# A change to a kernel

A Trainium2 kernel in raw Bass. Each change is traced through the code before it is run; then its result is given, and at the end why.

## The inputs

From the reference program:

~~~python
kernel_name = 'mk_hybrid_d1_jaxref_r8_26ca5f'
~~~

The reference program's inputs, by name, type and shape:

~~~text
L0_attn_a_x: float32 [16, 256, 128]
L0_attn_a_log_A_real: float32 [128, 64]
L0_attn_a_A_imag: float32 [128, 64]
L0_attn_a_C_re: float32 [128, 64]
L0_attn_a_C_im: float32 [128, 64]
L0_attn_a_log_dt: float32 [128]
L0_attn_a_D: float32 [128]
L0_attn_a_ln_w: float32 [128]
L0_attn_a_ln_b: float32 [128]
L0_attn_b_Wqkv: float32 [128, 384]
L0_attn_b_Wout: float32 [128, 128]
L0_ffn_gate_w: float32 [128, 8]
L0_ffn_gate_b: float32 [8]
L0_ffn_w1: float32 [8, 128, 512]
L0_ffn_b1: float32 [8, 512]
L0_ffn_w2: float32 [8, 512, 128]
L0_ffn_b2: float32 [8, 128]
L0_ffn_ws1: float32 [128, 512]
L0_ffn_bs1: float32 [512]
L0_ffn_ws2: float32 [512, 128]
L0_ffn_bs2: float32 [128]
~~~

## The kernel

This version passes the check below. Parts that the changes do not touch are left out, as marked.

~~~python
from contextlib import ExitStack
import numpy as np
import concourse.bass as bass
from concourse import mybir
ALU = mybir.AluOpType
ACT = mybir.ActivationFunctionType
AX = mybir.AxisListType
F32 = mybir.dt.float32
F16 = mybir.dt.float16
BF16 = mybir.dt.bfloat16
I32 = mybir.dt.int32
P = 128
D = 128
NB, SEQ = 16, 256
NT = NB * SEQ // P
TPB = SEQ // P
BANK = 512
EPS = 1e-5
NM = 64
LF = 16
NFFT = 2 * SEQ
NFT = NFFT // P
CB = BANK // D
NCG = NB // CB
ROUND = 12582912.0
TWO_PI_HI = 6.28125
TWO_PI_LO = 2 * np.pi - TWO_PI_HI
TURN = 6.283185
NE, HID = 8, 512
NX = NE + 1
MT = HID // P
GT = BANK // P
NG = NT // GT
WS = 1024.0
UN = 8
TS = 2 * P
SLOTS = 2 * NT * P // TS + NE
ROW = 2 * D + 2
NH, HD = 16, 8
GH, HG = 4, 4
WQ = 64.0
LOGIT = WQ * WQ * HD ** 0.5
LOWEST = -3.0e38
ARENA = 22 * 1024 + 512
class Bag:
    pass
def norm_statistics(dve, link, stats, m):
    me, mo = stats[:, :, 1], stats[:, :, 4]
    se, so = stats[:, :, 2], stats[:, :, 5]
    dve.tensor_tensor(m.a, me, mo, ALU.add)
    dve.tensor_tensor(m.d, me, mo, ALU.subtract)
    link(dve.tensor_tensor(m.s, se, so, ALU.add))
    dve.tensor_scalar(m.mean, m.a, 0.5, None, ALU.mult)
    dve.tensor_tensor(m.q, m.d, m.d, ALU.mult)
    link(dve.tensor_scalar(m.s, m.s, 1.0 / D, EPS, ALU.mult, ALU.add))
    return dve.scalar_tensor_tensor(m.vareps, m.q, 0.25, m.s, ALU.mult, ALU.add)
def rows_of(buffer, first, last):
    m = Bag()
    m.a, m.d, m.s, m.q, m.mean, m.vareps, m.rstd, m.nmr = (buffer[:, i, first:last] for i in range(8))
    return m
def stage_semaphores(nc, ctx, prefix):
    taken = []
    def sem(name):
        taken.append(nc.alloc_semaphore(name=prefix + name))
        return taken[-1]
    def clear():
        nc.clear_and_free_semaphores(taken)
        nc.all_engine_barrier()
    ctx.callback(clear)
    return sem
def weight_jobs(t):
    jobs = []
    for e in range(NX):
        jobs.append((t.dram["w1"][e], t.W1H[:, e, :], t.W1L[:, e, :], HID, WS))
        jobs.append((t.dram["w2"][e].rearrange("(m p) d -> p m d", p=P), t.W2H[:, e], t.W2L[:, e], HID, WS))
    jobs.append((t.dram["gate_w"], t.GWH, t.GWL, NE, WS))
    for k in range(2):
        s = slice(HG * k, HG * k + HG)
        jobs.append((t.dram["w_qk"][:, s, :], t.QKWH[:, s, :], t.QKWL[:, s, :], HG * P, WQ))
    jobs.append((t.dram["w_vo"], t.VOWH, t.VOWL, 2 * D, WQ))
    return jobs
def conv_stage(nc, t):
    with ExitStack() as ctx:
# ... lines 84 to 86 left out
        def carve(*shape):
            n = int(np.prod(shape))
            v = scratch[:, at[0]:at[0] + n]
            at[0] += n
            if len(shape) == 2:
                v = v.rearrange("p (a b) -> p a b", b=shape[1])
            if len(shape) == 3:
                v = v.rearrange("p (a b c) -> p a b c", b=shape[1], c=shape[2])
            return v
        FW = carve(TPB, NFFT)
        IV = carve(NFT, SEQ)
        PRM = carve(6, D)
        WLN = carve(2, D)
        OFF = carve(4)
        DCOL = carve(1)
        KEEP = carve(2)
        TMP = carve(24, D)
# ... lines 104 to 106 left out
        KCH = carve(SEQ)
        KLAG = carve(TPB, D)
        SPK = carve(4, 2, D)
        WHOLEB = t.XN[:, 0:LF, :]
        KDIG = PHR
        M4 = [v.rearrange("p a h -> p (a h)").rearrange("p (k n) -> p k n", n=BANK) for v in (KQ, PHR)]
        YS = scratch[:, mag_at:mag_at + 2 * NFT * BANK].rearrange("p (k n) -> p k n", n=BANK)
        RN = SINB.rearrange("p a h -> p (a h)").rearrange("p (k n) -> p k n", n=BANK)
        XN = t.XN
        ps = t.psum
# ... lines 117 to 131 left out
        NS = len(t.STG)
# ... lines 133 to 135 left out
        def staged(i):
            v = t.STG[i % NS][:, 0:jobs[i][3]]
            return v.rearrange("p (m d) -> p m d", d=D) if len(jobs[i][1].shape) == 3 else v
        EARLY = NS
# ... lines 140 to 142 left out
        C_RE, C_IM, LAR, AIM, LDT, DT = 2, 3, 0, 1, 4, 5
# ... lines 144 to 150 left out
            def load(i):
                if i >= NS:
                    sp.wait_ge(low, i - NS + 1)
                sp.dma_start(staged(i), jobs[i][0]).then_inc(job_in[i % NS], 16)
# ... lines 155 to 169 left out
            def link(ins):
                link.n += 1
                ins.then_inc(pool_step, 1)
                pool.wait_ge(pool_step, link.n)
# ... lines 174 to 198 left out
            def sums(g, k):
                pool.wait_ge(prod_ready, 2 * g + k + 1)
                if g >= 2:
                    pool.wait_ge(inv_mm, 2 * (g - 1))
                ys = YS[:, NFT * (g % 2) + k, :]
                yi = YS[:, NFT * (g % 2) + 2 + k, :]
                nc.gpsimd.tensor_tensor(ys, M4[k][:, 0, :], M4[k][:, 1, :], ALU.subtract)
                nc.gpsimd.tensor_tensor(yi, M4[k][:, 2, :], M4[k][:, 3, :], ALU.add).then_inc(ys_ready, 1)
            def root(g):
                s = slice(8 * g, 8 * g + 8)
                pool.wait_ge(r_var, g + 1)
                nc.gpsimd.tensor_tensor(m.rstd[:, s], m.vareps[:, s], t.MHALF[:, 0:8], ALU.pow).then_inc(r_rstd, 1)
            def finish(g):
                for tt in range(TPB if g < NCG - 1 else 1):
                    pool.wait_ge(scaled, 2 * g + tt + 1)
                    rn = RN[:, 2 * (g % 2) + tt, :].rearrange("p (b h) -> p b h", h=D)
                    res = t.RES[:, 2 * CB * g + tt:2 * CB * (g + 1):2, :]
                    link(nc.gpsimd.tensor_tensor(rn, rn, WLN[:, 1:2, :].broadcast_to([P, CB, D]), ALU.add))
                    nc.gpsimd.tensor_tensor(res, res, rn, ALU.add).then_inc(res_ready, 1)
# ... lines 218 to 254 left out
            def split_high(portion):
                for i in portion:
                    act.wait_ge(job_in[i % NS], 16 * (i // NS + 1))
                    nc.scalar.activation(jobs[i][1], staged(i), ACT.Copy, scale=jobs[i][4]).then_inc(high, 1)
# ... lines 259 to 264 left out
            def normalise(g):
                act.wait_ge(x_nmr, g + 1)
                for i in range(TPB * CB * g, TPB * CB * (g + 1)):
                    ins = nc.scalar.activation(XN[:, i, :], t.RES[:, i, :], ACT.Identity,
                                               bias=m.nmr[:, i:i + 1], scale=m.rstd[:, i:i + 1])
                ins.then_inc(xn_ready, 1)
# ... lines 271 to 296 left out
            def forward(g, k):
                n = 2 * g + k
                if n >= 2:
                    pe.wait_ge(prod_ready, n - 1)
                for i, ft in enumerate((k, 2 + k)):
                    for st in range(TPB):
                        ins = pe.matmul(ps[2 * (n % 2) + i], FW[:, st, P * ft:P * ft + P],
                                        XN[:, 2 * CB * g + st:2 * CB * (g + 1):2, :], start=(st == 0), stop=(st == TPB - 1))
                ins.then_inc(fwd_mm, 1)
            def inverse(g):
                pe.wait_ge(ys_ready, 2 * g + 2)
                for tt in range(TPB):
                    if g >= 2:
                        pe.wait_ge(rn_ready, 2 * (g - 2) + tt + 1)
                    for ft in range(NFT):
                        ins = pe.matmul(ps[6 - 2 * (g % 2) + tt], IV[:, ft, P * tt:P * tt + P], YS[:, NFT * (g % 2) + ft, :],
                                        start=(ft == 0), stop=(ft == NFT - 1))
                    ins.then_inc(inv_mm, 1)
# ... lines 315 to 348 left out
        def _(dve):
            def link(ins):
                link.n += 1
                ins.then_inc(dve_step, 1)
                dve.wait_ge(dve_step, link.n)
            link.n = 0
            tt_, ts, stt = dve.tensor_tensor, dve.tensor_scalar, dve.scalar_tensor_tensor
            def turn_rest(phase, whole):
                link(ts(whole, phase, ROUND, -ROUND, ALU.add, ALU.add))
                return tt_(phase, phase, whole, ALU.subtract)
            EA, DTC = PRM[:, LAR, :], PRM[:, DT, :]
            AR, R1, R16, E1R, SN = (TMP[:, i, :] for i in (0, 1, 2, 3, 4))
            CS = TMP[:, 5, :]
# ... lines 362 to 384 left out
            CRE, CIM, AIMC = PRM[:, C_RE, :], PRM[:, C_IM, :], PRM[:, AIM, :]
            dve.wait_ge(mags, 1)
            dve.wait_ge(sines, 2)
            EXD = MAG2[:, 1, :]
# ... lines 389 to 416 left out
            def x_statistics(g):
                tiles = slice(TPB * CB * g, TPB * CB * (g + 1))
                for i in range(tiles.start, tiles.stop):
                    ins = dve.bn_stats(t.STATS[:, i, :], t.RES[:, i, :])
                link(ins)
                norm_statistics(dve, link, t.STATS[:, tiles, :], rows_of(t.NRM, tiles.start, tiles.stop)).then_inc(x_var, 1)
            def x_offsets(g):
                m = rows_of(t.NRM, TPB * CB * g, TPB * CB * (g + 1))
                dve.wait_ge(x_rstd, g + 1)
                stt(m.nmr, m.mean, -1.0, m.rstd, ALU.mult, ALU.mult).then_inc(x_nmr, 1)
            def split_low(portion):
                for i in portion:
                    dve.wait_ge(high, i + 1)
                    stt(jobs[i][2], staged(i), jobs[i][4], jobs[i][1], ALU.mult, ALU.subtract).then_inc(low, 1)
# ... lines 431 to 449 left out
            FA, FB, FD = SPK[:, 0], SPK[:, 1], SPK[:, 2]
# ... lines 451 to 456 left out
            def wide(f):
                return f.rearrange("p (o h) -> p o h", o=1).broadcast_to([P, CB, D])
            def products(g, k):
                n = 2 * g + k
                dve.wait_ge(fwd_mm, n + 1)
                if n >= 2:
                    dve.wait_ge(ys_ready, n - 1)
                re = ps[2 * (n % 2)].rearrange("p (b h) -> p b h", h=D)
                im = ps[2 * (n % 2) + 1].rearrange("p (b h) -> p b h", h=D)
                out = M4[k].rearrange("p k (b h) -> p k b h", h=D)
                tt_(out[:, 0], re, wide(FA[:, k, :]), ALU.mult)
                tt_(out[:, 1], im, wide(FB[:, k, :]), ALU.mult)
                tt_(out[:, 2], re, wide(FB[:, k, :]), ALU.mult)
                tt_(out[:, 3], im, wide(FD[:, k, :]), ALU.mult).then_inc(prod_ready, 1)
            def statistics(g):
                for tt in range(TPB):
                    dve.wait_ge(inv_mm, 2 * g + tt + 1)
                    for b in range(CB):
                        ins = dve.bn_stats(t.STATS[:, 4 * tt + b, :], ps[6 - 2 * (g % 2) + tt][:, D * b:D * b + D])
                link(ins)
                mg = rows_of(t.NRM, NT + 8 * g, NT + 8 * g + 8)
                norm_statistics(dve, link, t.STATS[:, 0:8, :], mg).then_inc(r_var, 1)
                dve.wait_ge(r_rstd, g + 1)
                stt(mg.nmr, mg.mean, -1.0, mg.rstd, ALU.mult, ALU.mult).then_inc(r_nmr, 1)
            def scale(g):
                for tt in range(TPB):
                    dve.wait_ge(rn_ready, 2 * g + tt + 1)
                    rn = RN[:, 2 * (g % 2) + tt, :].rearrange("p (b h) -> p b h", h=D)
                    tt_(rn, rn, WLN[:, 0:1, :].broadcast_to([P, CB, D]), ALU.mult).then_inc(scaled, 1)
            def residual_statistics(g):
                dve.wait_ge(res_ready, 2 * g + 2 if g < NCG - 1 else 2 * g + 1)
                for i in range(TPB * CB * g, TPB * CB * (g + 1)):
                    dve.bn_stats(t.RSTATS[:, i, :], t.RES[:, i, :])
# ... lines 490 to 510 left out
CHUNK = 2 * GT
# ... lines 512 to 515 left out
    part = Bag()
    part.low = low
    def tiles(c):
        return slice(CHUNK * c, CHUNK * c + CHUNK)
    def gpsimd(pool):
        pool.wait_ge(var, 1)
        for c in range(NT // CHUNK):
            s = tiles(c)
            nc.gpsimd.tensor_tensor(m.rstd[:, s], m.vareps[:, s], t.MHALF[:, s], ALU.pow).then_inc(rstd, 1)
    def tensor(pe):
        for g in range(NG):
            c = g // 2
            pe.wait_ge(xn[c % 2], 2 * (c // 2) + g % 2 + 1)
            if g >= 4:
                pe.wait_ge(low, g - 3)
            for j in range(GT):
                ins = pe.transpose(t.psum[g % 4][:, P * j:P * j + P], t.XN[:, GT * g + j, :], t.ID)
            ins.then_inc(turned, 1)
# ... lines 534 to 547 left out
        def link(ins):
            link.n += 1
            ins.then_inc(dve_step, 1)
            dve.wait_ge(dve_step, link.n)
# ... lines 552 to 567 left out
    part.gpsimd, part.tensor, part.scalar, part.vector = gpsimd, tensor, scalar, vector
    return part
def shared_stage(nc, t, tag):
    with ExitStack() as ctx:
# ... lines 572 to 577 left out
        sent, second = [sem(f"sent{i}") for i in range(2)], sem("second")
        HF = t.arena[:, 0:2 * MT * BANK].rearrange("p (s m n) -> p s m n", m=MT, n=BANK)
        H16 = t.arena[:, 2 * MT * BANK:4 * MT * BANK].bitcast(F16).rearrange("p (s k m n) -> p s k m n", s=2, k=2, m=MT)
        e = NE
        BIAS = t.B1[:, e, :]
        ROWI = t.ROWS.bitcast(I32)
# ... lines 584 to 586 left out
        INC, POS, TEMP = (at[:, i * n:(i + 1) * n].rearrange("p (e t) -> p e t", t=NT) for i in range(5, 8))
        ONE = at[:, 8 * n:9 * n]
        CHOSEN = at[:, 9 * n:9 * n + n // 2].bitcast(F16).rearrange("p (e t) -> p e t", t=NT)
        S = at[:, 10 * n:10 * n + 8 * NT].rearrange("p (k t) -> p k t", t=NT)
        M1, M2, MV, GAP, DEN, PK = (S[:, i, :] for i in range(6))
        E8 = at[:, 11 * n:11 * n + 8 * NE].rearrange("p (k e) -> p k e", e=NE)
        LASTS, COUNT, TILES, UPTO, SHIFT = (E8[:, i, :] for i in range(5))
        CMP = at[0:1, 12 * n:12 * n + SLOTS * NE].rearrange("p (s e) -> p s e", e=NE)
        EIDF = at[0:1, 12 * n + SLOTS * NE:12 * n + SLOTS * (NE + 1)]
        block = ctx.enter_context(nc.Block())
        def wide(v):
            return v.rearrange("p (t o) -> p t o", o=1).broadcast_to([P, NT, NE])
        HALVES = [slice(NT // 2 * h, NT // 2 * (h + 1)) for h in range(2)]
        @block.gpsimd
        def _(pool):
# ... lines 602 to 609 left out
            for k in range(2):
                pool.wait_ge(placed, k + 1)
                for h, s in enumerate(HALVES):
                    if k == 1:
                        pool.wait_ge(sent[h], 16 * NT // 2)
                        nc.gpsimd.iota(ROWI[:, s, ROW // 2 - 1], pattern=[[P, NT // 2]], base=NT * P + NT // 2 * P * h,
                                       channel_multiplier=1).then_inc(second, 1)
                        pool.wait_ge(second, h + 1)
                    for i in range(NT // 2 * h, NT // 2 * (h + 1)):
                        nc.gpsimd.indirect_dma_start(xs, bass.IndirectOffsetOnAxis(ap=t.PLACE[:, k, i:i + 1], axis=0),
# ... lines 620 to 623 left out
        def _(pe):
# ... lines 625 to 634 left out
            def up(g):
                for m in range(MT):
                    pe.wait_ge(hidden, MT * g + m + 1)
                    ms, xs = slice(P * m, P * m + P), slice(BANK * g, BANK * (g + 1))
                    pe.matmul(t.psum[m], t.W1H[:, e, ms], t.XTH[:, xs], start=True, stop=False)
                    pe.matmul(t.psum[m], t.W1H[:, e, ms], t.XTL[:, xs], start=False, stop=False)
                    pe.matmul(t.psum[m], t.W1L[:, e, ms], t.XTH[:, xs], start=False, stop=True).then_inc(up_mm, 1)
            def down(g):
                pe.wait_ge(split, g + 3)
                pe.wait_ge(merged, g + 1)
                for j in range(GT):
                    out = t.psum[4 + g % 2][:, D * j:D * j + D]
                    pe.matmul(out, t.ONES16[0:2, :], t.B2P[0:2, e, :], start=True, stop=False)
                    for m in range(MT):
                        js = slice(P * j, P * j + P)
                        hh, hl = H16[:, g % 2, 0, m, js], H16[:, g % 2, 1, m, js]
                        pe.matmul(out, hh, t.W2H[:, e, m, :], start=False, stop=False)
                        pe.matmul(out, hh, t.W2L[:, e, m, :], start=False, stop=False)
# ... lines 653 to 678 left out
            def link(ins):
                link.n += 1
                ins.then_inc(dve_step, 1)
                dve.wait_ge(dve_step, link.n)
# ... lines 683 to 685 left out
            def first_of_largest(out, logits, largest):
                link(dve.tensor_reduce(largest, logits, AX.X, ALU.max))
                link(tt(EQ, logits, wide(largest), ALU.is_equal))
                link(tt(V, EQ, rank, ALU.mult))
                link(dve.tensor_reduce(MV, V, AX.X, ALU.max))
                link(tt(out, V, wide(MV), ALU.is_equal))
# ... lines 692 to 741 left out
            def split_step(g):
                dve.wait_ge(down_mm, g + 1)
                dve.wait_ge(hidden, MT * g + 2 * MT)
                dve.tensor_copy(H16[:, g % 2, 0], HF[:, g % 2]).then_inc(high, 1)
                dve.wait_ge(high, g + 1)
                dve.tensor_tensor(H16[:, g % 2, 1], HF[:, g % 2], H16[:, g % 2, 0], ALU.subtract).then_inc(split, 1)
            def merge_step(g):
                dve.wait_ge(down_mm, g + 3)
                res = t.RES[:, GT * g:GT * g + GT, :]
                stt(res, t.psum[4 + g % 2].rearrange("p (j d) -> p j d", d=D), 1.0 / WS, res, ALU.mult, ALU.add).then_inc(merged, 1)
# ... lines 752 to 756 left out
def routed_stage(nc, t, tag, store=None):
    with ExitStack() as ctx:
        sem = stage_semaphores(nc, ctx, f"s{tag}_")
        at = [0]
        def carve(dt, *shape):
            n = int(np.prod(shape))
            words = n if dt == F32 else n // 2
            v = t.arena[:, at[0]:at[0] + words]
            at[0] += words
            v = v if dt == F32 else v.bitcast(dt)
            names = "abcde"[:len(shape)]
            if len(shape) > 1:
                v = v.rearrange(f"p ({' '.join(names)}) -> p {' '.join(names)}", **dict(zip(names, shape)))
            return v
        NHALF = TS // P
        CT = 8
        SLOT = [carve(F16, NHALF, ROW) for _ in range(UN)]
        XST = [carve(F16, 2, TS) for _ in range(2)]
        HF = [carve(F32, MT, TS) for _ in range(2)]
        H16 = [carve(F16, 2, MT, TS) for _ in range(4)]
        Y = [carve(F32, NHALF, D) for _ in range(4)]
        BIAS = [carve(F32, MT) for _ in range(4)]
        BACK = [carve(F32, 2, CT, D) for _ in range(2)]
# ... lines 780 to 785 left out
        ps = t.psum
        UP = [t.psum_all[:, 2 + 2 * i:4 + 2 * i, :].rearrange("p b (m n) -> p (b m) n", n=TS) for i in range(2)]
        bias_set, second_weighted = sem("bias_set"), sem("second_weighted")
        block = ctx.enter_context(nc.Block())
        def after(eng, s, n):
            if not (isinstance(n, int) and n <= 0):
                eng.wait_ge(s, n)
        def rounds(eng, body):
            body(0, True, False)
            with eng.Fori(1, SLOTS // UN - 1) as k:
                body(k, False, False)
            body(SLOTS // UN - 1, False, True)
        def written(k, i):
            return k * (16 * NHALF * UN // 4) + 16 * NHALF * (i // 4 + 1)
        names = [0]
        def expert_values(eng, k, table):
            names[0] += 1
            regs = [eng.alloc_register(f"{tag}_experts{names[0]}_{i}") for i in range(UN)]
            eng.load(regs, t.EID[0:1, table, k, :])
            return [eng.snap(r, min_val=0, max_val=NE - 1) for r in regs]
        @block.sync
        def _(sp):
            tiles = xs.rearrange("(s h p) r -> s p h r", p=P, h=NHALF)
            def body(k, first, last):
                for i in range(UN):
                    after(sp, y_out[i % 4], written(k, i) - 16 * NHALF * (UN // 4))
                    sp.dma_start(SLOT[i].bitcast(I32), tiles[k * UN + i]).then_inc(slot_in[i], 16)
# ... lines 813 to 816 left out
            def fetch(c):
                for k in range(2):
                    sp.dma_start(BACK[c % 2][:, k], rows[:, k, CT * c:CT * c + CT]).then_inc(back_in[c % 2], 16)
# ... lines 820 to 831 left out
        def _(pool):
            def body(k, first, last):
                for i in range(UN):
                    after(pool, gated, k * UN + i)
                    after(pool, y_set, k * UN + i + 1)
                    nc.gpsimd.tensor_tensor(t.GATE[:, 0:1], t.MHALF[:, 0:1], t.MHALF[:, 0:1], ALU.add).then_inc(gated, 1)
                    for h in range(NHALF):
                        target = SLOT[i].bitcast(I32)[:, h, ROW // 2 - 1:ROW // 2]
                        nc.gpsimd.indirect_dma_start(yo, bass.IndirectOffsetOnAxis(ap=target, axis=0), Y[i % 4][:, h], None,
                                                     bounds_check=2 * NT * P - 1, oob_is_err=False).then_inc(y_out[i % 4], 16)
            rounds(pool, body)
        @block.tensor
        def _(pe):
            def turn(k, i):
                n = k * UN + i
                after(pe, slot_in[i], 16 * k + 16)
                after(pe, xt_set, n - 1)
                for part in range(2):
                    for h in range(NHALF):
                        at = TS * part + P * h
                        ins = pe.transpose(ps[i % 2].bitcast(F16)[:, at:at + P],
                                           SLOT[i][:, h, P * part:P * part + P], t.ID16)
                ins.then_inc(turned, 1)
            def up(k, i, e):
                n = k * UN + i
                after(pe, xt_set, n + 1)
                after(pe, hidden, n - 1)
                for m in range(MT):
                    out, ms = UP[i % 2][:, m, :], slice(P * m, P * m + P)
                    pe.matmul(out, t.W1H[:, e, ms], XST[i % 2][:, 0], start=True, stop=False)
                    pe.matmul(out, t.W1H[:, e, ms], XST[i % 2][:, 1], start=False, stop=False)
                    ins = pe.matmul(out, t.W1L[:, e, ms], XST[i % 2][:, 0], start=False, stop=True)
                ins.then_inc(up_mm, 1)
            def down(k, i, e):
# ... lines 866 to 868 left out
                for h in range(NHALF):
                    out = ps[6 + i % 2][:, D * h:D * h + D]
                    pe.matmul(out, t.ONES16[0:2, :], t.B2P[0:2, e, :], start=True, stop=False)
                    for m in range(MT):
                        hh, hl = (H16[i % 4][:, part, m, P * h:P * h + P] for part in range(2))
                        pe.matmul(out, hh, t.W2L[:, e, m, :], start=False, stop=False)
                        pe.matmul(out, hh, t.W2H[:, e, m, :], start=False, stop=False)
                        ins = pe.matmul(out, hl, t.W2H[:, e, m, :], start=False, stop=(m == MT - 1))
                ins.then_inc(down_mm, 1)
            def body(k, first, last):
                mine = expert_values(pe, k, 0)
                late = expert_values(pe, k, 1)
                if first:
                    turn(0, 0)
                for i in range(UN):
                    if not (last and i == UN - 1):
                        turn(k if i < UN - 1 else k + 1, (i + 1) % UN)
                    up(k, i, mine[i])
                    if not (first and i < 2):
                        down(k, i - 2, late[i])
                if last:
                    down(k, UN - 2, mine[UN - 2])
                    down(k, UN - 1, mine[UN - 1])
            rounds(pe, body)
        @block.scalar
        def _(act):
            def take(k, i):
                n = k * UN + i
                after(act, turned, n + 1)
                after(act, up_mm, n - 1)
                nc.scalar.activation(XST[i % 2], ps[i % 2].bitcast(F16)[:, 0:2 * TS].rearrange("p (k n) -> p k n", n=TS),
                                     ACT.Copy).then_inc(xt_set, 1)
            def body(k, first, last):
                if first:
                    take(0, 0)
                for i in range(UN):
                    n = k * UN + i
                    if not (last and i == UN - 1):
                        take(k if i < UN - 1 else k + 1, (i + 1) % UN)
                    after(act, bias_set, n + 1)
                    after(act, split, n - 1)
                    after(act, up_mm, n + 1)
                    for m in range(MT):
                        ins = nc.scalar.activation(HF[i % 2][:, m], UP[i % 2][:, m], ACT.Gelu,
                                                   bias=BIAS[i % 4][:, m:m + 1], scale=1.0 / WS)
                    ins.then_inc(hidden, 1)
# ... lines 915 to 923 left out
        def _(dve):
            def take_out(k, i):
                n = k * UN + i
                after(dve, down_mm, n + 1)
                after(dve, y_out[i % 4], written(k, i) - 16 * NHALF)
                dve.tensor_copy(Y[i % 4], ps[6 + i % 2][:, 0:NHALF * D].rearrange("p (h d) -> p h d", d=D)).then_inc(y_set, 1)
            def fetch_bias(i, e):
                dve.tensor_copy(BIAS[i % 4], t.B1[:, e, :]).then_inc(bias_set, 1)
            def body(k, first, last):
                ahead = expert_values(dve, k, 2)
                if first:
                    for i, e in enumerate(expert_values(dve, 0, 0)[0:2]):
                        fetch_bias(i, e)
                for i in range(UN):
                    n = k * UN + i
                    after(dve, hidden, n + 1)
                    after(dve, down_mm, n - 3)
                    dve.tensor_copy(H16[i % 4][:, 0], HF[i % 2]).then_inc(high, 1)
                    dve.wait_ge(high, n + 1)
                    dve.tensor_tensor(H16[i % 4][:, 1], HF[i % 2], H16[i % 4][:, 0], ALU.subtract).then_inc(split, 1)
                    if not (last and i >= UN - 2):
                        fetch_bias(i + 2, ahead[i])
                    if not (first and i < 2):
                        take_out(k, i - 2)
                if last:
                    take_out(k, UN - 2)
                    take_out(k, UN - 1)
# ... lines 951 to 966 left out
def attention_stage(nc, t):
    with ExitStack() as ctx:
# ... lines 969 to 971 left out
        def carve(dt, *shape):
            n = int(np.prod(shape))
            words = n if dt == F32 else n // 2
            v = t.arena[:, at[0]:at[0] + words]
            at[0] += words
            v = v if dt == F32 else v.bitcast(dt)
            names = "abcde"[:len(shape)]
            if len(shape) > 1:
                v = v.rearrange(f"p ({' '.join(names)}) -> p {' '.join(names)}", **dict(zip(names, shape)))
            return v
        QPAD = [carve(F16, HG, GH, SEQ) for _ in range(2)]
        KST = [carve(F16, HG, SEQ) for _ in range(2)]
        QST = carve(F16, HG, SEQ)
        HI = carve(F16, 2, SEQ)
        V32 = [carve(F32, TPB, NH, 32) for _ in range(2)]
        PR = [carve(F32, 3, BANK) for _ in range(2)]
        OT = [carve(F32, HG, SEQ) for _ in range(2)]
        ATT = carve(F32, TPB, D)
        ATH, ATL = carve(F16, SEQ), carve(F16, SEQ)
        MX = carve(F32, 2, TPB, GH, 2)
        M16 = carve(F16, 2, TPB, GH, 2, 2)
        MROW = [carve(F16, SEQ) for _ in range(2)]
        RC = carve(F32, TPB, NH)
        IDB, MASKB, MASKT = carve(BF16, P), carve(BF16, GH, P), carve(BF16, GH, P)
        ID16 = t.ID16
        CWF, CRF = carve(F32, 2 * HG, P), carve(F32, SEQ)
        CW, CR = carve(F16, 2 * HG, P), carve(F16, SEQ)
        LOWROW = t.LOW
        XH = t.XTH.rearrange("p (b n) -> p b n", n=SEQ)
        XL = t.XTL.rearrange("p (b n) -> p b n", n=SEQ)
        RESB = t.RES.rearrange("p (b t) d -> p b (t d)", t=TPB)
        ps = t.psum
        (consts_in, cleared, masks, cast, ready, m_high, rc_set) = (sem(n) for n in (
            "consts_in", "cleared", "masks", "cast", "ready", "m_high", "rc_set"))
        (proj, v_mm, hi, parts, vset, m_mm, m_red, m16, mt_mm, mrow_set) = (sem(n) for n in (
            "proj", "v_mm", "hi", "parts", "vset", "m_mm", "m_red", "m16", "mt_mm", "mrow_set"))
        qpad_in, mrow_in = [sem(f"qpad_in{h}") for h in range(2)], [sem(f"mrow_in{h}") for h in range(2)]
        (st_mm, exps, av_mm, ot_set, ft_mm, att, fa_mm, att_hi, att_lo, fo_mm, added) = (sem(n) for n in (
            "st_mm", "exps", "av_mm", "ot_set", "ft_mm", "att", "fa_mm", "att_hi", "att_lo", "fo_mm", "added"))
        block = ctx.enter_context(nc.Block())
        def after(eng, s, n):
            if not (isinstance(n, int) and n <= 0):
                eng.wait_ge(s, n)
        def steps(body):
            def peeled(b):
                body(b, b % 2, (0 <= b < NB, -1 <= b < NB - 1, b < NB - 2, 1 <= b, 2 <= b))
            return peeled, lambda b, q: body(b, q, (True, True, True, True, True))
        def pipeline(eng, body):
            peeled, full = steps(body)
            for b in range(-2, 2):
                peeled(b)
            with eng.Fori(0, (NB - 4) // 2) as k:
                for i in range(2):
                    full(2 * k + (2 + i), i)
            for b in range(NB - 2, NB + 1):
                peeled(b)
        @block.sync
        def _(sp):
            sp.dma_start(CWF[0:3], t.dram["cw"]).then_inc(consts_in, 16)
            sp.dma_start(CRF[0:3], t.dram["cr"]).then_inc(consts_in, 16)
            sp.wait_ge(ready, 1)
            def spread_q(c, r, h):
                after(sp, parts, 8 * c + 4 * h + 4)
                for g in range(GH):
                    q = slice(32 * g, 32 * g + 32)
                    sp.dma_start(QPAD[r][q, 2 * h:2 * h + 2, g, :], QST[q, 2 * h:2 * h + 2, :]).then_inc(qpad_in[h], 16)
            def spread_m(c, r, h):
                after(sp, mrow_set, 2 * c + h + 1)
                for g in range(GH):
                    for part in range(2):
                        row, src = 32 * g + 26 + part, 4 * g + 2 * part
                        sp.dma_start(QPAD[r][row:row + 1, 2 * h:2 * h + 2, g, :],
                                     MROW[h][src:src + 2, :]).then_inc(mrow_in[h], 16)
            def body(b, q, stages):
                second, first, projections, output, finished = stages
                if second:
                    spread_m(b, q, 1)
                if projections:
                    spread_q(b + 2, q, 0)
                if first:
                    spread_m(b + 1, 1 - q, 0)
                if projections:
                    spread_q(b + 2, q, 1)
            pipeline(sp, body)
        @block.gpsimd
        def _(pool):
            norm.gpsimd(pool)
            words = [v.rearrange("p G g n -> p (G g n)").bitcast(F32) for v in QPAD]
            for v in (words[0], words[1], V32[0], V32[1], IDB, MASKB, MASKT):
                nc.gpsimd.memset(v, 0.0).then_inc(cleared, 1)
            pool.wait_ge(cleared, 7)
            for v in V32:
                nc.gpsimd.memset(v[:, :, :, 8:9], 1.0).then_inc(masks, 1)
            nc.gpsimd.affine_select(out=IDB, in_=IDB, compare_op=ALU.not_equal, fill=1.0, base=0,
# ... lines 1066 to 1071 left out
        def _(pe):
            def project(c, G):
                for k in range(2):
                    out = ps[0][:, SEQ * k:SEQ * k + SEQ]
                    for i, (w, x) in enumerate(((t.QKWH, XH), (t.QKWH, XL), (t.QKWL, XH))):
                        pe.matmul(out, w[:, HG * k + G, :], x[:, c, :], start=(i == 0), stop=False)
                    ins = pe.matmul(out, CW[0:3, HG * k + G, :], CR[0:3, :], start=False, stop=True)
                ins.then_inc(proj, 1)
            def values(c):
                for tile in range(TPB):
                    js = slice(P * tile, P * tile + P)
                    for i, (x, w) in enumerate(((XH, t.VOWH), (XL, t.VOWH), (XH, t.VOWL))):
                        ins = pe.matmul(ps[0][:, js], x[:, c, js], w[:, 0:D], start=(i == 0), stop=(i == 2))
                ins.then_inc(v_mm, 1)
            def maxima(c, r, G, blocks):
                if G % 2 == 0 and 0 in blocks:
                    after(pe, qpad_in[G // 2], 64 * c + 64)
                for k in blocks:
                    n = 3 * G + k
                    bank = ps[2 + n % 2]
                    after(pe, m_red, 12 * c + n - 1)
                    if k == 0:
                        pe.matmul(bank, IDB, MASKB.rearrange("p g n -> p (g n)"), start=True, stop=False)
                        for g in range(GH):
                            ins = pe.matmul(bank[:, P * g:P * g + P], QPAD[r][:, G, g, 0:P], KST[r][:, G, 0:P],
                                            start=False, stop=(g == GH - 1))
                    else:
                        out = bank.rearrange("p (h t n) -> p h t n", t=TPB, n=P)
                        pe.matmul(out[:, :, 1, :], IDB, MASKB[:, 0:2, :], start=True, stop=False, skip_group_check=True)
                        for h in range(2):
                            g = 2 * (k - 1) + h
                            for tile in range(TPB):
                                ins = pe.matmul(out[:, h, tile, :], QPAD[r][:, G, g, P:2 * P],
                                                KST[r][:, G, P * tile:P * tile + P], start=False,
                                                stop=(h == 1 and tile == 1), skip_group_check=True)
                    ins.then_inc(m_mm, 1)
            def turn_maxima(c, h):
                after(pe, m16, 2 * c + h + 1)
                for tile in range(TPB):
                    ins = pe.transpose(ps[0].bitcast(F16)[0:16, P * tile:P * tile + P],
                                       M16[:, h, tile].rearrange("p g c h -> p (g c h)"), ID16)
                ins.then_inc(mt_mm, 1)
            def scores(b, q, G):
                if G % 2 == 0:
                    after(pe, mrow_in[G // 2], 128 * b + 128)
                after(pe, exps, 4 * b + G)
                for a in range(2):
                    out = ps[5 + a].rearrange("p (h t n) -> p h t n", t=TPB, n=P)
                    pe.matmul(out[:, :, 0, :], IDB, MASKT[:, 0:2, :], start=True, stop=False, skip_group_check=True)
                    pe.matmul(ps[5 + a], KST[q][:, G, 0:P], QPAD[q][:, G, 2 * a:2 * a + 2, :], start=False, stop=True,
                              skip_group_check=True)
                pe.matmul(ps[7], IDB, MASKT.rearrange("p g n -> p (g n)"), start=True, stop=False)
                pe.matmul(ps[7], KST[q][:, G, P:2 * P], QPAD[q][:, G, :, P:2 * P], start=False, stop=True).then_inc(st_mm, 1)
            def weigh(b, q, G):
                after(pe, exps, 4 * b + G + 1)
                if G == 0:
                    after(pe, vset, b + 1)
                if G % 2 == 0:
                    after(pe, ot_set, 2 * b - 1 + G // 2)
                half = ps[4][:, SEQ * (G % 2):SEQ * (G % 2) + SEQ]
                for g in range(GH):
                    out = half[32 * g:32 * g + 32, :]
                    early = PR[G % 2][:, g // 2, SEQ * (g % 2):SEQ * (g % 2) + SEQ]
                    late = PR[G % 2][:, 2, P * g:P * g + P]
                    pe.matmul(out, V32[q][:, 0, 4 * G + g, :], early, start=True, stop=False)
                    ins = pe.matmul(out[:, P:2 * P], V32[q][:, 1, 4 * G + g, :], late, start=False, stop=True)
                ins.then_inc(av_mm, 1)
            def turn_back(b, q, tile):
                if tile == 0:
                    after(pe, ot_set, 2 * b + 2)
                    after(pe, added, b)
                else:
                    after(pe, att, 2 * b + 1)
                for G in range(HG):
                    ins = pe.transpose(ps[1][:, P * G:P * G + P], OT[q][:, G, P * tile:P * tile + P], t.ID)
                ins.then_inc(ft_mm, 1)
            def turn_out(b):
                after(pe, att, 2 * b + 2)
                for tile in range(TPB):
                    ins = pe.transpose(ps[1][:, P * tile:P * tile + P], ATT[:, tile, :], t.ID)
                ins.then_inc(fa_mm, 1)
            def project_out(b):
                after(pe, att_lo, b + 1)
                for tile in range(TPB):
                    js, out = slice(P * tile, P * tile + P), slice(SEQ + P * tile, SEQ + P * tile + P)
                    for i, (x, w) in enumerate(((ATH, t.VOWH), (ATL, t.VOWH), (ATH, t.VOWL))):
                        ins = pe.matmul(ps[1][:, out], x[:, js], w[:, D:2 * D], start=(i == 0), stop=(i == 2))
                ins.then_inc(fo_mm, 1)
            def body(b, q, stages):
                second, first, projections, output, finished = stages
                for G in range(HG):
                    if second:
                        scores(b, q, G)
                    if G == 0 and second:
                        after(pe, vset, b + 1)
                        turn_maxima(b, 1)
                    if G == 2 and first:
                        if projections:
                            after(pe, parts, 8 * b + 20)
                        turn_maxima(b + 1, 0)
                    if first:
                        maxima(b + 1, 1 - q, G, (0, 1))
                    if projections:
                        if G % 2 == 0:
                            after(pe, mrow_set, 2 * b + 2 + G // 2)
                        after(pe, parts, 8 * b + 16 + 2 * G)
                        project(b + 2, G)
                    if first:
                        maxima(b + 1, 1 - q, G, (2,))
                    if output:
                        if G < TPB:
                            turn_back(b - 1, 1 - q, G)
                        elif G == 2:
                            turn_out(b - 1)
                        else:
                            project_out(b - 1)
                    if second:
                        weigh(b, q, G)
                    if first and G == HG - 1:
                        if projections:
                            after(pe, parts, 8 * b + 24)
                        after(pe, mrow_set, 2 * b + 3)
                        values(b + 1)
            norm.tensor(pe)
            pe.wait_ge(norm.low, NG)
            pe.wait_ge(cast, 2)
            pe.wait_ge(masks, 5)
            pipeline(pe, body)
        @block.scalar
        def _(act):
            norm.scalar(act)
# ... lines 1203 to 1205 left out
            nc.scalar.activation(RC[0:1, 0, 0:1], t.MHALF[0:1, 0:1], ACT.Exp).then_inc(cast, 1)
            act.wait_ge(cast, 3)
            act.wait_ge(masks, 2)
            act.sem_inc(ready, 1)
            def highs(c, G):
                after(act, proj, 4 * c + G + 1)
                nc.scalar.activation(HI, ps[0].rearrange("p (k n) -> p k n", n=SEQ), ACT.Copy).then_inc(hi, 1)
            def values(c, r):
                after(act, v_mm, c + 1)
                nc.scalar.activation(V32[r][:, :, :, 0:8], ps[0][:, 0:SEQ].rearrange("p (t h d) -> p t h d", t=TPB, d=8),
                                     ACT.Copy).then_inc(vset, 1)
            def maxima_rows(c, h):
                after(act, mt_mm, 2 * c + h + 1)
                after(act, mrow_in[h], 128 * c)
                nc.scalar.activation(MROW[h][0:16, :], ps[0].bitcast(F16)[0:16, 0:SEQ], ACT.Copy).then_inc(mrow_set, 1)
            def expo(b, G):
                after(act, st_mm, 4 * b + G + 1)
                after(act, av_mm, 4 * b + G - 1)
                nc.scalar.activation(PR[G % 2], t.psum_all[:, 5:8, :], ACT.Exp, scale=1.0 / LOGIT).then_inc(exps, 1)
            def take_out(b, q, half):
                after(act, av_mm, 4 * b + 2 * half + 2)
                nc.scalar.activation(OT[q][:, 2 * half:2 * half + 2, :], ps[4].rearrange("p (g n) -> p g n", n=SEQ),
                                     ACT.Copy).then_inc(ot_set, 1)
            def out_high(b):
                after(act, fa_mm, b + 1)
                nc.scalar.activation(ATH, ps[1][:, 0:SEQ], ACT.Copy).then_inc(att_hi, 1)
            def body(b, q, stages):
                second, first, projections, output, finished = stages
                for G in range(HG):
                    if second:
                        expo(b, G)
                    if G == 0 and second:
                        maxima_rows(b, 1)
                    if G == 2 and first:
                        maxima_rows(b + 1, 0)
                    if projections:
                        highs(b + 2, G)
                    if output and G == 2:
                        out_high(b - 1)
                    if second and G % 2 == 1:
                        take_out(b, q, G // 2)
                if first:
                    values(b + 1, 1 - q)
            pipeline(act, body)
        @block.vector
        def _(dve):
            norm.vector(dve)
            tt, ts, stt = dve.tensor_tensor, dve.tensor_scalar, dve.scalar_tensor_tensor
            def split(c, r, G):
                after(dve, hi, 4 * c + G + 1)
                if G % 2 == 0:
                    after(dve, qpad_in[G // 2], 64 * c)
                after(dve, st_mm, 4 * c + G - 7)
                for k, out in enumerate((QST, KST[r])):
                    stt(out[:, G, :], HI[:, k, :], LOWROW[:, k:k + 1], ps[0][:, SEQ * k:SEQ * k + SEQ],
                        ALU.mult, ALU.add).then_inc(parts, 1)
            def reduce(c, G):
                for k in range(3):
                    n = 3 * G + k
                    after(dve, m_mm, 12 * c + n + 1)
                    if k == 0:
                        out, src = MX[:, G // 2, 0, :, G % 2], ps[2 + n % 2].rearrange("p (g n) -> p g n", n=P)
                    else:
                        out, src = MX[:, G // 2, 1, 2 * (k - 1):2 * k, G % 2], ps[2 + n % 2].rearrange("p (g n) -> p g n", n=SEQ)
                    dve.tensor_reduce(out, src, AX.X, ALU.max).then_inc(m_red, 1)
            def split_maxima(c, h):
                after(dve, m_red, 12 * c + 6 * h + 6)
                after(dve, mt_mm, 2 * c + h - 1)
                mx = MX[:, h].rearrange("p t g h -> p (t g) h")
                hi_m, lo_m = (M16[:, h, :, :, i, :].rearrange("p t g h -> p (t g) h") for i in range(2))
                ts(hi_m, mx, -1.0 / 1024, None, ALU.mult).then_inc(m_high, 1)
                after(dve, m_high, 2 * c + h + 1)
                stt(lo_m, mx, -1.0 / 1024, hi_m, ALU.mult, ALU.subtract).then_inc(m16, 1)
            def normalise(b, tile):
                after(dve, ft_mm, 2 * b + tile + 1)
                src = ps[1].rearrange("p (h d) -> p h d", d=32)
                dve.reciprocal(RC[:, tile, :], src[:, :, 8]).then_inc(rc_set, 1)
                dve.wait_ge(rc_set, 2 * b + tile + 1)
                tt(ATT[:, tile, :].rearrange("p (h d) -> p h d", d=8), src[:, :, 0:8],
                   RC[:, tile, :].rearrange("p (h o) -> p h o", o=1).broadcast_to([P, NH, 8]), ALU.mult).then_inc(att, 1)
            def statistics(b):
                for tile in range(TPB):
                    dve.bn_stats(t.RSTATS[:, TPB * b + tile, :], t.RES[:, TPB * b + tile, :])
            def out_low(b):
                after(dve, att_hi, b + 1)
                tt(ATL, ps[1][:, 0:SEQ], ATH, ALU.subtract).then_inc(att_lo, 1)
            def add(b):
                after(dve, fo_mm, b + 1)
                stt(RESB[:, b, :], ps[1][:, SEQ:2 * SEQ], 1.0 / (WQ * WQ), RESB[:, b, :], ALU.mult, ALU.add).then_inc(added, 1)
            def body(b, q, stages):
                second, first, projections, output, finished = stages
                for G in range(HG):
                    if first:
                        reduce(b + 1, G)
                    if finished and G == 2:
                        after(dve, added, b - 1)
                    if projections:
                        split(b + 2, q, G)
                    if finished and G == 2:
                        statistics(b - 2)
                    if first and G % 2 == 1:
                        split_maxima(b + 1, G // 2)
                    if output:
                        if G < TPB:
                            normalise(b - 1, G)
                        elif G == 2:
                            out_low(b - 1)
                        else:
                            add(b - 1)
            pipeline(dve, body)
            dve.wait_ge(added, NB)
            statistics(NB - 1)
def host_tables():
    c = {}
    s = np.arange(SEQ)
    f = np.arange(SEQ)
    ang = 2 * np.pi * np.outer(s, f) / NFFT
    fwd = np.concatenate([np.cos(ang), -np.sin(ang)], 1)
# ... lines 1324 to 1337 left out
    c["rank"] = np.tile(np.arange(NE, 0, -1.0), (P, 1))
    slopes = 2.0 ** (-8.0 / NH * np.arange(1, NH + 1)) * LOGIT / WQ
    cw = np.zeros((3, 2, HG, GH, 32))
    cw[2, 0, :, :, 24:26] = WQ
    high = slopes.astype(np.float16).astype(np.float64)
    cw[0, 1, :, :, 24:26] = high.reshape(HG, GH, 1)
    cw[1, 1, :, :, 24:26] = (slopes - high).astype(np.float16).astype(np.float64).reshape(HG, GH, 1)
    cw[2, 1, :, :, 26:28] = 1024
    c["cw"] = cw.reshape(3, 2 * HG, P)
    c["cr"] = np.stack([np.arange(SEQ), np.arange(SEQ), np.ones(SEQ)])
    c["slotno"] = np.arange(SLOTS).reshape(1, SLOTS)
# ... lines 1349 to 1356 left out
def build(nc, dram):
    with ExitStack() as ctx:
        t = Bag()
        t.dram = dram
        def sb(name, shape, dt=F32):
            return ctx.enter_context(nc.sbuf_tensor(name, shape, dt))
# ... lines 1363 to 1369 left out
        t.psum_all = ctx.enter_context(nc.psum_tensor("banks", [P, 8, BANK], F32))[:]
# ... lines 1371 to 1373 left out
        t.GWH, t.GWL = sb("GWH", [P, NE], F16)[:], sb("GWL", [P, NE], F16)[:]
        t.QKWH, t.QKWL = sb("QKWH", [P, 2 * HG, P], F16)[:], sb("QKWL", [P, 2 * HG, P], F16)[:]
        t.VOWH, t.VOWL = sb("VOWH", [P, 2 * D], F16)[:], sb("VOWL", [P, 2 * D], F16)[:]
        t.XTH, t.XTL = sb("XTH", [P, NT * P], F16)[:], sb("XTL", [P, NT * P], F16)[:]
# ... lines 1378 to 1395 left out
def kernel(**inputs):
    import concourse.bacc as bacc
    from concourse.bass_utils import run_bass_kernel_spmd
    def of(name):
        return np.asarray(inputs["L0_" + name])
    def both(a):
        return np.concatenate([a.T, a.T], 0)
# ... lines 1403 to 1411 left out
    arrays["b2_rows"] = np.broadcast_to(np.concatenate([of("ffn_b2"), of("ffn_bs2")[None]]), (2, NX, D))
    qkv = of("attn_b_Wqkv").reshape(D, 3, HG, GH, 1, HD)
    w_qk = np.zeros((D, 2, HG, GH, 4, HD), np.float32)
    w_qk[:, :, :, :, 0:3] = qkv[:, 0:2]
    arrays["w_qk"] = w_qk.reshape(D, 2 * HG, P)
    arrays["w_vo"] = np.concatenate([of("attn_b_Wqkv")[:, 2 * D:], of("attn_b_Wout")], 1)
    arrays["gate_w"] = of("ffn_gate_w")
# ... lines 1419 to 1421 left out
    dram = {k: nc.dram_tensor("in_" + k, v.shape, F32, kind="ExternalInput").ap() for k, v in arrays.items()}
    for tag in "fg":
        dram["slots" + tag] = nc.dram_tensor("slots_" + tag, (SLOTS * TS, ROW // 2), I32).ap()
        dram["expert_out" + tag] = nc.dram_tensor("expert_out_" + tag, (2 * NT * P, D), F32).ap()
    dram["out"] = nc.dram_tensor("out_x", (NB, SEQ, D), F32, kind="ExternalOutput").ap()
# ... lines 1427 to 1430 left out
~~~

## The check

Each version is built for the chip and then run in the instruction-level simulator with its race detector on. The run must end, and the outputs must be finite and agree with the reference within bounds. A version can fail by a data race, a semaphore race, a deadlock, NaN or inf, wrong values, a read of memory that it has not written, or a refusal by the build. The simulator fills memory that was never written with NaN and refuses most reads of bytes that still belong to an earlier tile. The race detector takes semaphore waits and drains, with what follows from them, as order. Queue order serves between TensorE's matmuls and transposes, except in the row-tile case below; on another engine it does not order a compute instruction's write after an earlier compute instruction's read, whatever the distance. It also counts as data races, when nothing orders them, two engines on one PSUM bank and 32-partition quadrant, reads included; two matmuls from different row tiles of one tiling mode into one bank and quadrant; and two Pool instructions in which different Q7 cores both read or both write the same 16 partitions, the cores being counted from each operand's start partition. A wait on an engine's compute instruction covers its earlier compute instructions. Most reads of SBUF or PSUM bytes last written under another tensor's name are refused, padding included.

## Change 1, to the kernel above

~~~diff
--- before.py
+++ after.py
@@ -1038,10 +1038,9 @@
             def spread_m(c, r, h):
                 after(sp, mrow_set, 2 * c + h + 1)
                 for g in range(GH):
-                    for part in range(2):
-                        row, src = 32 * g + 26 + part, 4 * g + 2 * part
-                        sp.dma_start(QPAD[r][row:row + 1, 2 * h:2 * h + 2, g, :],
-                                     MROW[h][src:src + 2, :]).then_inc(mrow_in[h], 16)
+                    row = 32 * g + 26
+                    sp.dma_start(QPAD[r][row:row + 2, 2 * h:2 * h + 2, g, :],
+                                 MROW[h][4 * g:4 * g + 4, :]).then_inc(mrow_in[h], 16)
             def body(b, q, stages):
                 second, first, projections, output, finished = stages
                 if second:
@@ -1081,7 +1080,7 @@
                 for tile in range(TPB):
                     js = slice(P * tile, P * tile + P)
                     for i, (x, w) in enumerate(((XH, t.VOWH), (XL, t.VOWH), (XH, t.VOWL))):
-                        ins = pe.matmul(ps[0][:, js], x[:, c, js], w[:, 0:D], start=(i == 0), stop=(i == 2))
+                        ins = pe.matmul(ps[1][:, js], x[:, c, js], w[:, 0:D], start=(i == 0), stop=(i == 2))
                 ins.then_inc(v_mm, 1)
             def maxima(c, r, G, blocks):
                 if G % 2 == 0 and 0 in blocks:
@@ -1113,7 +1112,7 @@
                 ins.then_inc(mt_mm, 1)
             def scores(b, q, G):
                 if G % 2 == 0:
-                    after(pe, mrow_in[G // 2], 128 * b + 128)
+                    after(pe, mrow_in[G // 2], 64 * b + 64)
                 after(pe, exps, 4 * b + G)
                 for a in range(2):
                     out = ps[5 + a].rearrange("p (h t n) -> p h t n", t=TPB, n=P)
@@ -1163,7 +1162,9 @@
                     if second:
                         scores(b, q, G)
                     if G == 0 and second:
-                        after(pe, vset, b + 1)
+                        if first:
+                            after(pe, parts, 8 * b + 16)
+                        after(pe, mrow_set, 2 * b + 1)
                         turn_maxima(b, 1)
                     if G == 2 and first:
                         if projections:
@@ -1179,6 +1180,8 @@
                     if first:
                         maxima(b + 1, 1 - q, G, (2,))
                     if output:
+                        if G == 0 and second:
+                            after(pe, vset, b + 1)
                         if G < TPB:
                             turn_back(b - 1, 1 - q, G)
                         elif G == 2:
@@ -1188,9 +1191,6 @@
                     if second:
                         weigh(b, q, G)
                     if first and G == HG - 1:
-                        if projections:
-                            after(pe, parts, 8 * b + 24)
-                        after(pe, mrow_set, 2 * b + 3)
                         values(b + 1)
             norm.tensor(pe)
             pe.wait_ge(norm.low, NG)
@@ -1212,11 +1212,11 @@
                 nc.scalar.activation(HI, ps[0].rearrange("p (k n) -> p k n", n=SEQ), ACT.Copy).then_inc(hi, 1)
             def values(c, r):
                 after(act, v_mm, c + 1)
-                nc.scalar.activation(V32[r][:, :, :, 0:8], ps[0][:, 0:SEQ].rearrange("p (t h d) -> p t h d", t=TPB, d=8),
+                nc.scalar.activation(V32[r][:, :, :, 0:8], ps[1][:, 0:SEQ].rearrange("p (t h d) -> p t h d", t=TPB, d=8),
                                      ACT.Copy).then_inc(vset, 1)
             def maxima_rows(c, h):
                 after(act, mt_mm, 2 * c + h + 1)
-                after(act, mrow_in[h], 128 * c)
+                after(act, mrow_in[h], 64 * c)
                 nc.scalar.activation(MROW[h][0:16, :], ps[0].bitcast(F16)[0:16, 0:SEQ], ACT.Copy).then_inc(mrow_set, 1)
             def expo(b, G):
                 after(act, st_mm, 4 * b + G + 1)
@@ -1232,12 +1232,12 @@
             def body(b, q, stages):
                 second, first, projections, output, finished = stages
                 for G in range(HG):
-                    if second:
-                        expo(b, G)
                     if G == 0 and second:
                         maxima_rows(b, 1)
                     if G == 2 and first:
                         maxima_rows(b + 1, 0)
+                    if second:
+                        expo(b, G)
                     if projections:
                         highs(b + 2, G)
                     if output and G == 2:
~~~

### Trace

1. Hunks in order.
- `spread_m`: two DMAs per g become one, `QPAD[r][row:row+2, 2h:2h+2, g, :]` from `MROW[h][4g:4g+4, :]`. Semaphore `mrow_in[h]`.
- PE `values(c)`: output moves from `ps[0][:, js]` to `ps[1][:, js]`, columns 0:256 of bank 1.
- `scores`: the wait on `mrow_in[G // 2]` becomes 64b+64.
- PE body, G == 0: the `vset` wait before `turn_maxima(b, 1)` becomes `parts` 8b+16 (if first) and `mrow_set` 2b+1.
- PE body: `vset` b+1 is waited before `turn_back(b-1, ...)` at G == 0, if output and second.
- PE body, G == 3: the waits on `parts` and `mrow_set` before `values(b+1)` are removed.
- ACT `values`: reads `ps[1][:, 0:SEQ]`. `maxima_rows` waits `mrow_in[h]` at 64c.
- ACT body: both `maxima_rows` calls move ahead of `expo(b, G)`.

2. Does the merged DMA move the same bytes? For g=1 the old code used part 0: row 58 from sources 4,5, and part 1: row 59 from sources 6,7. The new one has rows 58:60, two heads-groups, 256 columns, from sources 4..7. In iteration order the destination is (row 58, j0), (58, j1), (59, j0), (59, j1) against 4,5,6,7, so the mapping is identical. Both sides hold 1024 fp16. The destination has dims [2,2,256] and the source [4,256]; partitions are stepped by dim 0 on each side. The passing form already joined [1,2,256] to [2,256]. Whether the builder splits a source's partition dim against two destination dims is not printed here; it stays a small residual doubt.

3. Do the counts agree? Four DMAs of 16 give 64 per (c, h). `scores(0)` waits 64, `scores(5)` waits 384 and `scores(15)` waits 1024, equal to 16 batches of 64. `maxima_rows(c, h)` waits 64c, meaning that all spreads through c-1 are done. For c=0 `after` skips the wait. These hold.

4. Is bank 0 still protected at `turn_maxima(b, 1)`? Its last users are `project(b+1, 3)` from body b-1 and the transposes of `turn_maxima(b, 0)`. `split(b+1, ., 3)` on DVE brings `parts` to 8(b+1)+8 = 8b+16, which is waited. The ACT read by `highs` precedes it through `hi`. `maxima_rows(b, 0)` brings `mrow_set` to 2b+1, waited too. For b=15 `first` is false and no `project(16)` exists; the last was project(15), in body 13, whose parts were waited in body 14 (8·14+16 = 128). Bank 0 closes here.

5. Bank 0 at G == 2, body 14, without projections: `turn_maxima(15, 0)` follows `scores(14, 2)`, which waits `mrow_in[1]` at 960. That comes from `spread_m(14, 1)`, which waited `mrow_set` 30, so `maxima_rows(14, 1)` has read. With projections, `project(b+2, 0)` waits `mrow_set` 2b+2 and `project(b+2, 2)` waits 2b+3. All hold.

6. Can the ACT reorder deadlock? At G=0, `maxima_rows(b, 1)` needs `mt_mm` 2b+2, so PE must pass `scores(b, 0)`: `exps` 4b, met by the previous body. At G=2, `maxima_rows(b+1, 0)` needs PE past `weigh(b, 1)` (`exps` 4b+2, issued at G=1), `scores(b, 2)` (`exps` 4b+2), `parts` 8b+20 from `split(b+2, 1)`, fed by `highs(b+2, 1)` at G=1, and `m16` 2b+3 from DVE at G=1. None needs `expo(b, 2)`. No cycle appears.

7. Bank 1, early side. `values(b)` of body b-1 is read by ACT and `vset` b+1 is waited before `turn_back(b-1, 0)` writes the bank. In body 0 there is no output, and `weigh(0, ., 0)` waits `vset` 1 before `values(1)`. That side is ordered.

8. Bank 1, late side: is everything that reads it finished before `values(b+1)` writes? Take b=1, where first and output both hold. At G=3 PE issues `project_out(0)`, writing `ps[1][:, 256:512]` with `fo_mm` to 1, then `weigh(1, ., 3)`, then `values(2)` into `ps[1][:, 0:256]`. DVE at G=3 runs `add(0)`: `after(dve, fo_mm, b + 1)`, then `stt(RESB[...], ps[1][:, SEQ:2 * SEQ], ...)` with `added` to 1. Both follow `project_out(0)`. What orders them to each other?

9. The PE waits after `project_out(0)` are those of `weigh(1, ., 3)`: `exps` 8 only, since G is odd and not 0. `expo(1, 3)` on ACT waits `st_mm` 8 and `av_mm` 6, which are PE increments. ACT's preceding instructions in this body also wait `proj`, `fa_mm`, `mt_mm` and `mrow_in`, none of them from `add(0)`. `values(2)` itself now has no wait. PE's only wait on `added` is in `turn_back(b, q, 0)`, `after(pe, added, b)`, which comes in the next body. So the DVE read of bank 1 and the PE writes to it are unordered. They use different columns, but all quadrants and the same bank; the Trainium skill's PSUM page says a collision goes by bank and quadrant, whatever the columns.

10. Does some earlier DVE result imply `add(0)`? The `m_red` and `parts` counts that PE waited for in G=3 come from instructions before `add(0)` in DVE order, and `add(0)` itself needs `fo_mm`, issued after those waits. So they cannot cover it. ACT `values(2)` reads bank 1 after `v_mm` 3, also with nothing after `add(0)`; a second unordered pair with DVE.

11. `out_low(0)` and `out_high(0)` also read columns 0:256. `project_out(0)` waits `att_lo` 1, which follows both, so the data there is safe; only the `add` pair stays open.

12. Weighing: counts, row mapping, bank 0 and progress all close. The builder's treatment of the [2,2,256] against [4,256] pair is the sole chance of an earlier stop. The fault met first is forecast as the unordered use of PSUM bank 1 between DVE `add(b-1)` and PE `values(b+1)`, present from body 1 on. It follows from the wait structure, not from timing, so the race detector should report it.

Verdict before the run: it fails with a data race (chance of passing: 4 in 100).

### Result

The version failed with a data race.

~~~text
PsumBankConflict: PSUM bank conflict (core 0): DVE READ(banks) and the earlier PE WRITE(banks) both use PSUM bank 1, partitions 0-31, and nothing orders them: the earlier instruction is PE instruction #3036 and engine DVE is only synchronized with PE instructions through #3022.
Prior Instruction I-7384 :  PE Matmult out=[dt.float32@banks_set+640:[[4096, 128], [1, 128]]] in=[dt.float16@VOWL_set:[[256, 128], [1, 128]], dt.float16@XTH_set+640:[[4096, 128], [1, 128]]] start_tensor_calc=False stop_tensor_calc=True tile_size=(128, 128) tile_position=(0, 0)  update:S[a_v_mm]++1
Current Instruction I-8857 : DVE TensorScalarPtr wait:S[a_fo_mm]>=1 out=[dt.float32@RES_set:[[4096, 128], [1, 256]]] in=[dt.float32@banks_set+768:[[4096, 128], [1, 256]], 0.000244140625, dt.float32@RES_set:[[4096, 128], [1, 256]]] op0=AluOpType.mult reverse0=False op1=AluOpType.add reverse1=False apply_transpose=False is_tensor_scalar_addr=False is_scalar_tensor_tensor=True is_tensor_tensor_scan=False negate_second_output=False  update:S[a_added]++1
~~~

## Trying a fix

Steps 8 and 9 found it: PE write `banks_set+640` from `XTH_set+640` is `values(2)`'s last matmul; the DVE read `banks_set+768`, `fo_mm` 1, is `add(0)`, synchronized only through PE #3022. In body b, `values(b + 1)` must wait for `added` b.

~~~diff
--- before.py
+++ after.py
@@ -1192,4 +1192,5 @@
                         weigh(b, q, G)
                     if first and G == HG - 1:
+                        after(pe, added, b)
                         values(b + 1)
             norm.tensor(pe)
~~~

`add(b - 1)` brings `added` to b, so its read precedes the `values(b + 1)` matmuls and the ACT read that follows `v_mm`. In bodies -1 and 0 the wait is skipped. `add(b - 1)` needs `project_out(b - 1)` and the G == 3 projection and maxima, all issued earlier on PE, so no cycle appears. The next increment needs a later `project_out`. The remaining risk is a second hidden fault in bank 0 or the merged DMA. Chance of passing: 90 in 100.

The patched version passed the check.

The run confirms that the wait for `added` b closes the conflict, and the check finds no second fault; the patched version was not run on a chip. The patch cures the fault with the order that the bank rule asks for. It gives up the overlap of `add(b - 1)` with `values(b + 1)`, and keeps the merged DMA, the move to bank 1 and the ACT reorder. No other printed place needs mending.

## Why change 1 failed

The deciding rule is the check's and the PSUM page's: two engines conflict by bank and 32-partition quadrant, whatever the columns. In the passing kernel `values` wrote bank 0, behind the waits on `parts` 8b+24 and `mrow_set` 2b+3, while `add` used bank 1.

On a chip, accesses that overlap raise `PSUM_COLLISION` and spoil the read, by the PSUM page. Whether these overlap in time is not run.

The trace in hindsight. The forecast of a data race was right, and steps 8 and 9 decided it; their counts and the late wait on `added` recount correctly. The runs settle the doubt of steps 2 and 12: the build accepted the merged [2,2,256] against [4,256] DMA, and the patched version passed with it in place. Step 10's second pair, the ACT read in `values(2)` against `add(0)`, was real by the same rule. The patched version lacks it, because that read waits for `v_mm` 3, which now follows `added` 1.

To carry over. When a matmul group moves to another PSUM bank, list every access by another engine, read or write, to the quadrants it uses in the new bank, whatever the columns. For each one, find the waits, direct or through other engines, that order it before or after the group's matmuls and the read of their result.
